# Weight scale setup: power of two taken on one partition before the broadcast, bf16 broadcast matmul, renumbered scale steps

A Trainium2 kernel in raw Bass, reviewed for correctness before it was run.

## The reference

~~~python
import numpy as np
import jax
import jax.numpy as jnp
def _softmax(x, axis=-1):
    return jax.nn.softmax(x, axis=axis)
def _gelu(x):
    return jax.nn.gelu(x, approximate=True)
def _silu(x):
    return jax.nn.silu(x)
def _sigmoid(x):
    return jax.nn.sigmoid(x)
def _layernorm(x, axis=-1, eps=1e-05):
    m = jnp.mean(x, axis=axis, keepdims=True)
    v = jnp.var(x, axis=axis, keepdims=True)
    return (x - m) / jnp.sqrt(v + eps)
def _scatter_add(tgt, idx, src, axis=0):
    return tgt.at[idx].add(src)
def _segment_sum(src, seg, n):
    return jax.ops.segment_sum(src, seg, n)
kernel_name = 'mk_adj_preln_d1_adj_r2_e262c9'
def setup_inputs(seed: int=0):
    np.random.seed(seed)
    _w = jnp.asarray
    def _rec_inputs():
        import jax
        import jax.numpy as jnp
        _gk = jax.random.key(seed)
        x = -0.0002422 + 1 * jax.random.normal(jax.random.fold_in(_gk, 1), (64, 128, 512), jnp.float32)
        _w = (1.0 + jnp.arange(128, dtype=jnp.float32)) ** (-0.5)
        _w = _w / _w.mean()
        _pij = jnp.clip(0.03125 * _w[:, None] * _w[None, :], 0.0, 1.0)
        _a = jax.random.uniform(jax.random.fold_in(_gk, 2), (64, 128, 128)) < _pij
        adj = _a.astype(jnp.int32)
        return (x, adj)
    x, adj = _rec_inputs()
    def _L0_gnn_setup():
        import jax, jax.numpy as jnp
        import numpy as np
        IN_DIM = 512
        OUT_DIM = 512
        BATCH = 128
        NUM_OBJS = 100
        key = jax.random.key(seed)
        k1, k2, k3, k4, k5 = jax.random.split(key, 5)
        stdv = 1.0 / np.sqrt(OUT_DIM)
        feature = jax.random.normal(k1, (BATCH, NUM_OBJS, IN_DIM), dtype=jnp.float32)
        graph = jax.random.randint(k2, (BATCH, NUM_OBJS, NUM_OBJS), 0, 2, dtype=jnp.int32)
        weight = jax.random.uniform(k3, (IN_DIM, OUT_DIM), dtype=jnp.float32, minval=-stdv, maxval=stdv)
        wq = jax.random.uniform(k4, (IN_DIM, OUT_DIM), dtype=jnp.float32, minval=-stdv, maxval=stdv)
        wk = jax.random.uniform(k5, (IN_DIM, OUT_DIM), dtype=jnp.float32, minval=-stdv, maxval=stdv)
        return {'feature': feature, 'graph': graph, 'weight': weight, 'wq': wq, 'wk': wk}
    _L0_gnn_all = _L0_gnn_setup()
    _L0_gnn_in = {k: v for k, v in _L0_gnn_all.items() if k in ('weight', 'wq', 'wk')}
    del _L0_gnn_all
    return {'x': x, 'adj': adj, 'L0_gnn_weight': _L0_gnn_in['weight'], 'L0_gnn_wq': _L0_gnn_in['wq'], 'L0_gnn_wk': _L0_gnn_in['wk']}
def reference(x, adj, L0_gnn_weight, L0_gnn_wq, L0_gnn_wk):
    import jax
    import jax.numpy as jnp
    def _L0_gnn_ref(feature, graph, weight, wq, wk):
        import jax, jax.numpy as jnp
        import numpy as np
        IN_DIM = 512
        OUT_DIM = 512
        BATCH = 128
        NUM_OBJS = 100
        output = jnp.einsum('bni,io->bno', feature, weight)
        q = jnp.einsum('bni,io->bno', feature, wq)
        k = jnp.einsum('bni,io->bno', feature, wk)
        alpha = jnp.einsum('bno,bmo->bnm', q, k)
        alpha = jnp.maximum(alpha, 0.0) * (graph != 0).astype(alpha.dtype)
        alpha = jax.nn.softmax(alpha, axis=1)
        return jnp.einsum('bnm,bmo->bno', alpha, output)
    h = jnp.maximum(_layernorm(x, axis=-1), 0.0)
    x = x + _L0_gnn_ref(h, adj, L0_gnn_weight, L0_gnn_wq, L0_gnn_wk)
    return x
_drawn_inputs = setup_inputs
def setup_inputs(seed=0):
    import zlib
    import numpy as np
    out = dict(_drawn_inputs(seed))
    spreads = {}
    factors = {}
    for name, (base, spread) in spreads.items():
        noise = np.random.default_rng([zlib.crc32(name.encode()), seed]).standard_normal(out[name].shape)
        drawn = base * np.exp(spread * noise) if base else spread * noise
        out[name] = jnp.asarray(drawn.astype(out[name].dtype))
    for name, factor in factors.items():
        out[name] = (out[name] * factor).astype(out[name].dtype)
    return out
~~~

## The kernel before

This version passed the check below.

Parts that the change does not touch are left out, as marked.

~~~python
import concourse.bass as bass
from concourse import mybir
from contextlib import ExitStack
def graph_attention_kernel(nc, x, adj, weight, wq, wk, out):
    F32, F16, BF16, I32 = mybir.dt.float32, mybir.dt.float16, mybir.dt.bfloat16, mybir.dt.int32
    ALU = mybir.AluOpType
    ACT = mybir.ActivationFunctionType
    AX = mybir.AxisListType
    B, N, D = x.shape
    K = D // N
    GB = 4
    G = B // GB
    HG, HD, HK = GB // 2, D // 2, K // 2
    UNROLL = 4
    LAST = G - 1
    FIRST = 2
    LOOPED = FIRST + 1
    TURNS = (LAST - 2 - LOOPED) // UNROLL
    REST = range(LOOPED + TURNS * UNROLL, LAST)
    SCALE_STEPS = 12
    KEY_SCALED, QUERY_SCALED, M_SCALED, W_SCALED = 3, 6, 7, 11
    W_SHIFT = 12
    WARM = 6
    PARTS = (2, 3)
    EPS = 1e-5
    H_SCALE = 2.0 ** 10
    W_TOP = 2.0 ** 13
    T_SCALE = 2.0 ** 15 / (H_SCALE * D * W_TOP)
    P_SCALE = 2.0 ** 14
    EXP_MASK = 0x7F800000
    INV_BITS = float(0x7F000000)
    assert N == 128 and D == 512 and B % GB == 0 and TURNS > 1 and len(REST) >= 2 and LAST % 2
    def later(g):
        return not (isinstance(g, int) and g == 0)
    S1, S2, S3, S4 = range(4)
    T1, T2, T3, T4 = range(4)
    N_P1, N_P5, N_P2, N_P6, N_P7, N_P3, N_P4 = range(1, 8)
    OPERANDS = {N_P1: ((0, 0), (0, 0)), N_P2: ((0, 1), (1, 0)), N_P3: (S4, (1, 1)), N_P4: ((1, 1), T4),
                N_P5: (S1, T1), N_P6: (S2, T2), N_P7: (S3, T3)}
    def made(g, n):
        return 7 * g + (n - 7 * FIRST)
    def made_v(g, n):
        if isinstance(g, int) and g == LAST and n in (N_P2, N_P6):
            n = N_P2 + N_P6 - n
        return made(g, n)
# ... lines 46 to 55 left out
    with ctx:
        def sb(name, shape, dt):
            return ctx.enter_context(nc.sbuf_tensor(name, shape, dt))
        def pb(name, shape, dt):
            return ctx.enter_context(nc.psum_tensor(name, shape, dt))
        def sem(name):
            return ctx.enter_context(nc.semaphore(name))
        x_sb = sb("x_sb", [N, UNROLL, GB, D], F32)
        adj_sb = sb("adj_sb", [N, 2, GB, N], I32)
        mask = sb("mask", [N, 2, GB, N], BF16)
        maskT = sb("maskT", [N, 2, GB, N], BF16)
# ... lines 67 to 76 left out
        spare = sb("spare", [N, 4, HG, HD], F32)
        last_out, last_p32 = s32[:, 0].rearrange("p a b -> p (a b)"), s32[:, 1].rearrange("p a (b n) -> p (a b) n", n=N)
        p5_t, p5_v, c22_t, c22_v = (spare[:, k].rearrange("p a b -> p (a b)") for k in range(4))
        w_sb = sb("w_sb", [N, K, D], F32)
        wt32 = sb("wt32", [N, 4, HK, HD], F32)
        w_hi = sb("w_hi", [N, K, D], F16)
        w_lo = sb("w_lo", [N, K, D], F16)
        m_hi = sb("m_hi", [N, K, D], F16)
        m_lo = sb("m_lo", [N, K, D], F16)
        wt_hi = sb("wt_hi", [N, 4, HK, HD], F16)
        wt_lo = sb("wt_lo", [N, 4, HK, HD], F16)
        mt_hi = sb("mt_hi", [N, 4, HK, HD], F16)
        mt_lo = sb("mt_lo", [N, 4, HK, HD], F16)
        wq_sb = hn_hi[:, 1].rearrange("p a d -> p (a d)").bitcast(F32).rearrange("p (k d) -> p k d", k=K)
        wk_sb = hn_lo[:, 1].rearrange("p a d -> p (a d)").bitcast(F32).rearrange("p (k d) -> p k d", k=K)
        wqT = hT_hi[:, 1].rearrange("p a k n -> p (a k n)").bitcast(F32).rearrange("p (k r n) -> p k r n", k=K, r=K)
        wkT = hT_lo[:, 1].rearrange("p a k n -> p (a k n)").bitcast(F32).rearrange("p (k r n) -> p k r n", k=K, r=K)
        wk_hi, wk_lo = hn_lo[:, 1, 0:K], hn_lo[:, 1, K:2 * K]
        wk_scaled = spare[:, 0:3].rearrange("p k a d -> p k (a d)")
        wq_hi, wq_lo = (t[:, 0:2].rearrange("p f a d -> p f (a d)").rearrange("p f (k n) -> p f k n", k=K)
                        for t in (mt_hi, mt_lo))
        m32 = x_sb[:, 3]
        mt32 = spare
        ident = sb("ident", [N, N], F32)
        ones = sb("ones", [1, N], F32)
        top_col = sb("top_col", [1, 3], F32)
        w_max = sb("w_max", [N, 3, K], F32)
        w_top = sb("w_top", [N, 3], F32)
        w_top2 = sb("w_top2", [N, 3], F32)
        pow2 = sb("pow2", [N, 3], F32)
        scale_of = sb("scale_of", [N, 3], F32)
        m_scale = sb("m_scale", [N, 1], F32)
        s_unscale = sb("s_unscale", [N, 1], F32)
        out_unscale = sb("out_unscale", [N, 1], F32)
        raw_stats = sb("raw_stats", [N, GB, 6], F32)
        mean_var = sb("mean_var", [N, GB, 2], F32)
        eps = sb("eps", [N, GB], F32)
        minus_one = sb("minus_one", [N, GB], F32)
        minus_half = sb("minus_half", [N, GB], F32)
        h_scale = sb("h_scale", [N, GB], F32)
        inv_std = sb("inv_std", [N, GB], F32)
        var_eps = sb("var_eps", [N, GB], F32)
        neg_mean = sb("neg_mean", [N, GB], F32)
        rstd = sb("rstd", [N, GB], F32)
        shift = sb("shift", [N, GB], F32)
        W, QUERY, KEY = range(3)
        w_scale, key_scale, query_scale = (scale_of[:, i:i + 1] for i in (W, KEY, QUERY))
        m_factor = W_TOP / (4 * D)
        M_BACK = m_factor / 2.0 ** (2 * W_SHIFT)
        row_max = sb("row_max", [N, GB], F32)
        shift_max = sb("shift_max", [N, GB], F32)
        alpha = sb("alpha", [N, GB, N], F32)
        exps = sb("exps", [N, GB, N], F32)
# ... lines 130 to 137 left out
        TA, TB, TE, VA, VB, VE, FREE = range(7)
        M_BANK = [bank[k][:] for k in range(K)]
# ... lines 140 to 142 left out
            return [bank[k][:] for k in ((TB, TE, TA, FREE) if g == 1 else (VB, VE, FREE, TA))]
        def out_bank(g):
            if isinstance(g, int) and g == 0:
                return [bank[VB][:], bank[VE][:], bank[VA][:], s_flat]
            if isinstance(g, int) and g == LAST:
                return [bank[TB][:], bank[TE][:], bank[TA][:], bank[FREE][:]]
            return [bank[FREE][:], s_flat, bank[TA][:], bank[FREE][:]]
        last_half = [bank[FREE][:, :HD], s_flat[:, :HD]]
        wT_bank = [bank[k][:].rearrange("p (k n) -> p k n", k=K) for k in (VB, VE, VA, TE)]
        top_bank = bank[FREE]
        x0_loaded = [sem(f"x0_loaded{k}") for k in range(2)]
        x_loaded = [sem(f"x_loaded{s}") for s in range(UNROLL)]
        adj_loaded = [sem(f"adj_loaded{s}") for s in range(2)]
        stored = [sem(f"stored{s}") for s in range(UNROLL)]
        w_loaded = [sem(f"w_loaded{k}") for k in range(2)]
        wq_loaded = [sem(f"wq_loaded{r}") for r in range(K)]
        wk_loaded = [sem(f"wk_loaded{r}") for r in range(K)]
        ident_zeroed = sem("ident_zeroed")
        alpha_zeroed = sem("alpha_zeroed")
        consts_made = sem("consts_made")
        ident_made = sem("ident_made")
        top_step = sem("top_step")
        top_filled = sem("top_filled")
        w_maxed = sem("w_maxed")
        scale_step = sem("scale_step")
        w_hi_made = sem("w_hi_made")
        w_split = sem("w_split")
        wt_summed = sem("wt_summed")
        wt_hi_made = sem("wt_hi_made")
        wt_split = sem("wt_split")
        wkT_filled = sem("wkT_filled")
        wqT_filled = sem("wqT_filled")
        wkT_copied = sem("wkT_copied")
        wk_scaled_made = sem("wk_scaled_made")
        wk_hi_made = sem("wk_hi_made")
        wk_lo_pool = sem("wk_lo_pool")
        wk_lo_vec = sem("wk_lo_vec")
        wq_hi_made = sem("wq_hi_made")
        wq_lo_made = sem("wq_lo_made")
        wqT_copied = sem("wqT_copied")
        m_filled = sem("m_filled")
        m_copied = sem("m_copied")
        m_hi_made = sem("m_hi_made")
        m_split = sem("m_split")
        mt_summed = sem("mt_summed")
        mt_hi_made = sem("mt_hi_made")
        mt_split = sem("mt_split")
        whole_v = sem("whole_v")
        whole_t = sem("whole_t")
# ... lines 192 to 329 left out
        def _(pool):
# ... lines 331 to 334 left out
            nc.gpsimd.memset(h_scale[:], H_SCALE).then_inc(consts_made, 1)
            nc.gpsimd.memset(ones[:], 1.0).then_inc(consts_made, 1)
            pool.wait_ge(ident_zeroed, 1)
            nc.gpsimd.affine_select(out=ident[:], in_=ident[:], compare_op=ALU.not_equal, fill=1.0, base=0,
                                    pattern=[[-1, N]], channel_multiplier=1).then_inc(ident_made, 1)
            def first_scales(g, f):
# ... lines 341 to 344 left out
                nc.gpsimd.tensor_tensor(var_eps[:, c], mean_var[:, c, 1], eps[:, c], ALU.add).then_inc(ln_step, 1)
                nc.gpsimd.tensor_tensor(neg_mean[:, c], mean_var[:, c, 0], minus_one[:, c], ALU.mult).then_inc(ln_step, 1)
                pool.wait_ge(ln_step, n + 2)
                nc.gpsimd.tensor_tensor(inv_std[:, c], var_eps[:, c], minus_half[:, c], ALU.pow).then_inc(ln_step, 1)
                pool.wait_ge(ln_step, n + 3)
                nc.gpsimd.tensor_tensor(rstd[:, c], inv_std[:, c], h_scale[:, c], ALU.mult).then_inc(ln_step, 1)
                pool.wait_ge(ln_step, n + 4)
                nc.gpsimd.tensor_tensor(shift[:, c], neg_mean[:, c], rstd[:, c], ALU.mult).then_inc(rstd_made, 1)
            def layernorm_scales(g):
                pool.wait_ge(meanvar_made, GB * g + GB)
                pool.wait_ge(h_made, GB * g)
                nc.gpsimd.tensor_tensor(var_eps[:], mean_var[:, :, 1], eps[:], ALU.add).then_inc(ln_step, 1)
                nc.gpsimd.tensor_tensor(neg_mean[:], mean_var[:, :, 0], minus_one[:], ALU.mult).then_inc(ln_step, 1)
                pool.wait_ge(ln_step, 4 * g + 10)
                nc.gpsimd.tensor_tensor(inv_std[:], var_eps[:], minus_half[:], ALU.pow).then_inc(ln_step, 1)
                pool.wait_ge(ln_step, 4 * g + 11)
                nc.gpsimd.tensor_tensor(rstd[:], inv_std[:], h_scale[:], ALU.mult).then_inc(ln_step, 1)
                pool.wait_ge(ln_step, 4 * g + 12)
                nc.gpsimd.tensor_tensor(shift[:], neg_mean[:], rstd[:], ALU.mult).then_inc(rstd_made, 1)
            def lo_of_h(g, s, b):
                pool.wait_ge(h_hi_made, GB * g + b + 1)
# ... lines 366 to 384 left out
            def sums_of_h(g, s):
# ... lines 386 to 392 left out
                sum_s4(g)
            def lows_of_sums(g, s, scales=None, scales_at=None):
                for n, f in enumerate((S1, S3, S2, S4)):
                    if n == scales_at:
# ... lines 397 to 454 left out
            nc.gpsimd.tensor_tensor(last_p32, exps[:], row_inv[:].unsqueeze(2).to_broadcast([N, GB, N]),
                                    ALU.mult).then_inc(last_p, 1)
            pool.wait_ge(out_filled, GB * LAST)
            pool.wait_ge(last_p, 1)
# ... lines 459 to 467 left out
        def _(act):
# ... lines 469 to 564 left out
            def hi_of_last_p(g, graphs):
                act.wait_ge(inv_made, g + 1)
                act.wait_ge(out_filled, GB * g)
                for b in graphs:
                    nc.scalar.activation(p_hi[:, b], exps[:, b], ACT.Copy, scale=row_inv[:, b:b + 1]).then_inc(p_hi_made, 1)
            def period(i, j, nxt2=True):
                g = i * UNROLL + j
                s2 = (j + 2) % UNROLL
# ... lines 573 to 624 left out
            nc.scalar.activation(wqT[:, :, 1], wT_bank[1], ACT.Copy).then_inc(wqT_copied, 1)
            act.wait_ge(scale_step, KEY_SCALED)
            act.wait_ge(wkT_copied, K)
            for k in range(K):
# ... lines 629 to 633 left out
            def hi_of_wq(r):
                act.wait_ge(wqT_filled, r + 1)
                act.wait_ge(scale_step, QUERY_SCALED)
                nc.scalar.activation(wq_hi[:, r - 2], wT_bank[r % 2], ACT.Copy, scale=query_scale).then_inc(wq_hi_made, 1)
            for r in PARTS:
# ... lines 639 to 644 left out
            def copy_m(k):
                act.wait_ge(m_split, k + 1)
                nc.scalar.activation(m32[:, k], M_BANK[k], ACT.Copy,
                                     scale=m_scale[:] if k not in PARTS else M_BACK).then_inc(m_copied, 1)
            act.wait_ge(scale_step, W_SCALED)
            for k in range(K):
                nc.scalar.activation(w_hi[:, k], w_sb[:, k], ACT.Copy, scale=w_scale).then_inc(w_hi_made, 1)
# ... lines 652 to 747 left out
        def _(vec):
# ... lines 749 to 760 left out
            def lo_of_t(g, n, src, p, q):
                vec.wait_ge(t_hi, 4 * g + n + 1)
                nc.vector.scalar_tensor_tensor(t_quadrant(tT_lo, p, q), src.rearrange("p (c b n) -> p c b n", c=HK, b=HG),
                                               T_SCALE, t_quadrant(tT_hi, p, q), ALU.mult, ALU.subtract).then_inc(t_split, 1)
            def lo_of_v(g, n, src, p, q):
                vec.wait_ge(v_hi_made, 4 * g + n + 1)
                nc.vector.scalar_tensor_tensor(v_quadrant(v_lo, p, q), src.rearrange("p (b d) -> p b d", b=HG),
                                               T_SCALE, v_quadrant(v_hi, p, q), ALU.mult, ALU.subtract).then_inc(v_split, 1)
            def sum_x_t(g):
                vec.wait_ge(t_filled, made(g, N_P6))
# ... lines 771 to 782 left out
            def make_mask(g, s, loads):
                vec.wait_ge(adj_loaded[s], 16 * loads)
                if not isinstance(g, int) or g > 1:
                    vec.wait_ge(maskT_landed[s], 16 * (loads - 1))
                nc.vector.tensor_scalar(mask[:, s], adj_sb[:, s], 0.0, None, ALU.not_equal).then_inc(mask_made, 1)
            def softmax_shift(g, s, loads):
                vec.wait_ge(scores_filled, g + 1)
# ... lines 790 to 792 left out
                nc.vector.scalar_tensor_tensor(alpha[:], s_bank[:], 0.0, maskT[:, s], ALU.max,
                                               ALU.mult).then_inc(scores_read, 1)
                vec.wait_ge(scores_read, g + 1)
                nc.vector.tensor_reduce(row_max[:], alpha[:], AX.X, ALU.max).then_inc(max_found, 1)
                vec.wait_ge(max_found, g + 1)
                nc.vector.tensor_scalar(shift_max[:], row_max[:], s_unscale[:], -1.0, ALU.mult,
                                        ALU.mult).then_inc(shift_made, 1)
            def softmax_sum(g):
                vec.wait_ge(exp_made, GB * g + GB)
                nc.vector.tensor_scalar(row_sum_s[:], row_sum[:], 1.0 / P_SCALE, None,
                                        ALU.mult).then_inc(sum_scaled, 1)
                vec.wait_ge(sum_scaled, g + 1)
                if later(g):
                    vec.wait_ge(p_made, g)
                nc.vector.reciprocal(row_inv[:], row_sum_s[:]).then_inc(inv_made, 1)
            def probabilities(g):
                vec.wait_ge(inv_made, g + 1)
                nc.vector.tensor_tensor(exps[:], exps[:], row_inv[:].unsqueeze(2).to_broadcast([N, GB, N]),
                                        ALU.mult).then_inc(p_made, 1)
            def lo_of_p(g):
                vec.wait_ge(p_hi_made, GB * g + GB)
                nc.vector.tensor_tensor(p_lo[:], exps[:], p_hi[:], ALU.subtract).then_inc(p_split, GB)
            def residual(g, s, b):
                vec.wait_ge(out_filled, GB * g + b + 1)
                nc.vector.scalar_tensor_tensor(x_sb[:, s, b], out_bank(g)[b], out_unscale[:], x_sb[:, s, b],
                                               ALU.mult, ALU.add).then_inc(out_read, 1)
            def lo_of_whole_v(g, b):
                vec.wait_ge(v_hi_made, GB * g + b + 1)
                nc.vector.scalar_tensor_tensor(v_lo[:, b], v_bank(g)[b], T_SCALE, v_hi[:, b], ALU.mult,
                                               ALU.subtract).then_inc(v_split, 1)
            def lo_of_whole_t(g, c):
                vec.wait_ge(t_hi, K * g + c + 1)
                nc.vector.scalar_tensor_tensor(tT_lo[:, c], t_bank(g)[c].rearrange("p (b n) -> p b n", b=GB), T_SCALE,
                                               tT_hi[:, c], ALU.mult, ALU.subtract).then_inc(t_split, 1)
            def lo_of_mt(f):
                vec.wait_ge(mt_hi_made, f + 1)
                nc.vector.tensor_tensor(mt_lo[:, f], mt32[:, f], mt_hi[:, f], ALU.subtract).then_inc(mt_split, 1)
            def period(i, j, nxt=True, nxt2=True):
                g = i * UNROLL + j
                def stats2(b):
# ... lines 833 to 886 left out
                lo_of_v(g, 1, c22_v, 1, 1)
                lo_of_v(g, 2, bank[VE][:], 0, 1)
                lo_of_v(g, 3, bank[VB][:], 1, 0)
            def stats_first(b):
                if b % HG == 0:
                    vec.wait_ge(x0_loaded[b // HG], 16)
                nc.vector.bn_stats(raw_stats[:, b], x_sb[:, 0, b]).then_inc(stats_taken, 1)
                vec.wait_ge(stats_taken, b + 1)
                mean_variance(0, b)
            def stats_all(g, s, b):
                stats(g, s, 1, b)
                vec.wait_ge(stats_taken, GB * g + b + 1)
                mean_variance(g, b)
            def lo_of_wt(f):
                vec.wait_ge(wt_hi_made, f + 1)
                nc.vector.scalar_tensor_tensor(wt_lo[:, f], wt32[:, f], w_scale, wt_hi[:, f], ALU.mult,
                                               ALU.subtract).then_inc(wt_split, 1)
            def weight_max(w, dst):
                nc.vector.tensor_reduce(dst, w, AX.X, ALU.max, apply_absolute_value=True).then_inc(w_maxed, 1)
            nc.vector.memset(alpha[:, 0:2], 0.0).then_inc(alpha_zeroed, 1)
            def top(i):
                nc.vector.tensor_reduce(w_top[:, i:i + 1], w_max[:, i], AX.X, ALU.max).then_inc(top_step, 1)
            def top_row(i, n):
                vec.wait_ge(top_filled, 2 * n + 1)
                nc.vector.tensor_reduce(top_col[:, i:i + 1], top_bank[0:1, 0:N], AX.X, ALU.max).then_inc(top_step, 1)
            def power(i, n, steps):
                vec.wait_ge(top_filled, 2 * n + 2)
                nc.vector.tensor_scalar(w_top2[:, i:i + 1], top_bank[:, N:N + 1], 2.0 ** -60, 2.0 ** 60, ALU.max,
                                        ALU.min).then_inc(scale_step, 1)
                vec.wait_ge(scale_step, steps + 1)
                nc.vector.tensor_scalar(pow2[:, i:i + 1].bitcast(I32), w_top2[:, i:i + 1].bitcast(I32), EXP_MASK, None,
                                        ALU.bitwise_and).then_inc(scale_step, 1)
                vec.wait_ge(scale_step, steps + 2)
                nc.vector.tensor_scalar(scale_of[:, i:i + 1].bitcast(I32), pow2[:, i:i + 1].bitcast(I32), -1.0,
                                        INV_BITS + W_SHIFT * 2.0 ** 23, ALU.mult, ALU.add).then_inc(scale_step, 1)
            def key_max(r):
                vec.wait_ge(wk_loaded[r], 16)
                weight_max(wk_sb[:, r], w_max[:, KEY, r:r + 1])
            def query_max(r):
                vec.wait_ge(wq_loaded[r], 16)
                weight_max(wq_sb[:, r], w_max[:, QUERY, r:r + 1])
            def lo_of_wq(r):
                vec.wait_ge(wq_hi_made, r - PARTS[0] + 1)
                nc.vector.scalar_tensor_tensor(wq_lo[:, r - 2], wT_bank[r % 2], query_scale, wq_hi[:, r - 2], ALU.mult,
                                               ALU.subtract).then_inc(wq_lo_made, 1)
            def lo_of_wk(k):
                vec.wait_ge(wk_hi_made, k + 1)
                nc.vector.scalar_tensor_tensor(wk_lo[:, k], wkT[:, k].rearrange("p r n -> p (r n)"), key_scale, wk_hi[:, k],
                                               ALU.mult, ALU.subtract).then_inc(wk_lo_vec, 1)
            for r in range(K):
                key_max(r)
            vec.wait_ge(w_maxed, K)
            top(KEY)
            query_max(0)
            top_row(KEY, 0)
            query_max(1)
            power(KEY, 0, 0)
            query_max(2)
            query_max(3)
            vec.wait_ge(w_maxed, 2 * K)
            top(QUERY)
            stats_first(0)
            stats_first(1)
            top_row(QUERY, 1)
            power(QUERY, 1, KEY_SCALED)
            stats_first(2)
            stats_first(3)
            vec.wait_ge(scale_step, QUERY_SCALED)
            nc.vector.scalar_tensor_tensor(m_scale[:], key_scale, M_BACK, query_scale, ALU.mult, ALU.mult).then_inc(scale_step, 1)
            nc.vector.scalar_tensor_tensor(s_unscale[:], pow2[:, QUERY:QUERY + 1], 1.0 / (H_SCALE ** 2 * T_SCALE * m_factor),
                                           pow2[:, KEY:KEY + 1], ALU.mult, ALU.mult).then_inc(scale_step, 1)
            for k in range(2):
                vec.wait_ge(w_loaded[k], 16)
                weight_max(w_sb[:, HK * k:HK * (k + 1)], w_max[:, W, HK * k:HK * (k + 1)])
            vec.wait_ge(w_maxed, 2 * K + 2)
            top(W)
            lo_of_wq(PARTS[0])
            top_row(W, 2)
            for r in PARTS[1:]:
                lo_of_wq(r)
            power(W, 2, M_SCALED + 1)
            lo_of_wk(3)
            for k in range(K):
                vec.wait_ge(w_hi_made, k + 1)
                nc.vector.scalar_tensor_tensor(w_lo[:, k], w_sb[:, k], w_scale, w_hi[:, k], ALU.mult,
                                               ALU.subtract).then_inc(w_split, 1)
            nc.vector.tensor_scalar(out_unscale[:], pow2[:, W:W + 1], 1.0 / (P_SCALE * H_SCALE * T_SCALE * 2.0 ** W_SHIFT), None,
                                    ALU.mult).then_inc(scale_step, 1)
            stats_all(1, 1, 0)
            stats_all(1, 1, 1)
            for k in range(K):
                vec.wait_ge(m_hi_made, k + 1)
                nc.vector.scalar_tensor_tensor(m_lo[:, k], M_BANK[k], m_scale[:] if k not in PARTS else M_BACK, m_hi[:, k], ALU.mult,
                                               ALU.subtract).then_inc(m_split, 1)
            stats_all(1, 1, 2)
            stats_all(1, 1, 3)
            make_mask(0, 0, 1)
            make_mask(1, 1, 1)
            for b in range(GB):
                stats_all(2, 2, b)
            lo_of_whole_t(0, 0)
            lo_of_whole_v(0, 0)
            lo_of_whole_v(0, 1)
            lo_of_whole_t(0, 1)
            lo_of_whole_v(0, 2)
# ... lines 992 to 995 left out
            lo_of_whole_v(0, 3)
            vec.wait_ge(scale_step, SCALE_STEPS)
            softmax_shift(0, 0, 1)
            lo_of_wt(2)
# ... lines 1000 to 1044 left out
            for r in range(HG):
                vec.wait_ge(v_hi_made, 4 * LAST + 2)
                nc.vector.scalar_tensor_tensor(v_lo[:, r, HD:], bank[VE][:, r * HD:(r + 1) * HD], T_SCALE,
                                               v_hi[:, r, HD:], ALU.mult, ALU.subtract).then_inc(v_split, 1)
            lo_of_v(LAST, 2, c22_v, 1, 1)
            for r in range(HG):
                vec.wait_ge(v_hi_made, 4 * LAST + 4)
                nc.vector.scalar_tensor_tensor(v_lo[:, HG + r, :HD], bank[VB][:, r * HD:(r + 1) * HD], T_SCALE,
                                               v_hi[:, HG + r, :HD], ALU.mult, ALU.subtract).then_inc(v_split, 1)
            for b in (0, 2):
                residual(LAST, LAST % UNROLL, b)
            for f in range(2):
                vec.wait_ge(out_filled, B + f)
                o = x_sb[:, LAST % UNROLL, GB - 1, HD * f:HD * (f + 1)]
                nc.vector.scalar_tensor_tensor(o, last_half[f], out_unscale[:], o,
                                               ALU.mult, ALU.add).then_inc(out_read, 1)
        @block.tensor
        def _(pe):
            def left(part, s, a):
# ... lines 1064 to 1070 left out
            def product_t(s, n, dst, first):
# ... lines 1072 to 1074 left out
                for c in range(HK):
                    o = dst[:, c * HD:(c + 1) * HD].rearrange("p (b n) -> p b n", b=HG)
                    cols = slice(c * N, (c + 1) * N)
                    for k in range(HK):
                        nc.tensor.matmul(o, bh[:, k, cols], ah[:, :, k], start=first and c == 0 and k == 0, stop=False,
                                         skip_group_check=True)
                        nc.tensor.matmul(o, bh[:, k, cols], al[:, :, k], start=False, stop=False, skip_group_check=True)
                        last = nc.tensor.matmul(o, bl[:, k, cols], ah[:, :, k], start=False, stop=k == HK - 1,
                                                skip_group_check=True)
                last.then_inc(t_filled, 1)
            def product_v(s, n, dst, first):
# ... lines 1086 to 1088 left out
                for r in range(HG):
                    o = dst[:, r * HD:(r + 1) * HD]
                    for k in range(HK):
                        nc.tensor.matmul(o, ah[:, r, k], bh[:, k], start=first and r == 0 and k == 0, stop=False,
                                         skip_group_check=True)
                        nc.tensor.matmul(o, ah[:, r, k], bl[:, k], start=False, stop=False, skip_group_check=True)
                        last = nc.tensor.matmul(o, al[:, r, k], bh[:, k], start=False, stop=k == HK - 1,
                                                skip_group_check=True)
                last.then_inc(v_filled, 1)
            def scores(g, s, quadrants=True):
                for b in range(GB):
                    if b % HG == 0:
                        pe.wait_ge(t_split, 4 * g + (3 if quadrants and b == 0 else 4))
                    o = s_bank[:, b]
                    for k in range(K):
                        nc.tensor.matmul(o, hT_hi[:, s, b, k], tT_hi[:, k, b], start=k == 0, stop=False)
                        nc.tensor.matmul(o, hT_hi[:, s, b, k], tT_lo[:, k, b], start=False, stop=False)
                        last = nc.tensor.matmul(o, hT_lo[:, s, b, k], tT_hi[:, k, b], start=False, stop=k == K - 1)
                last.then_inc(scores_filled, 1)
            def product_out(g, b):
                dst = out_bank(g)[b]
                nc.tensor.matmul(dst, p_hi[:, b], v_hi[:, b], start=True, stop=False)
                nc.tensor.matmul(dst, p_hi[:, b], v_lo[:, b], start=False, stop=False)
                nc.tensor.matmul(dst, p_lo[:, b], v_hi[:, b], start=False, stop=True).then_inc(out_filled, 1)
            def outs(g):
                pe.wait_ge(p_split, GB * g + 1)
# ... lines 1115 to 1127 left out
            def period(i, j):
# ... lines 1129 to 1131 left out
                if g == FIRST:
                    pe.wait_ge(v_split, GB + HG + 1)
                product_t(s, N_P1, bank[TA][:], True)
                if g == FIRST:
                    product_v(s, N_P1, bank[VA][:], True)
                pe.wait_ge(sT_landed[s], 2 * 16 * sum_turn(i, j))
                if g == FIRST:
                    pe.wait_ge(v_split, GB + HG)
                first_use(g, mt_split, T1)
                product_t(s, N_P5, bank[TE][:], True)
                if g > FIRST:
                    pe.wait_ge(v_split, 4 * g)
                    product_v(s, N_P1, bank[VA][:], True)
                first_use(g, wt_split, T1)
                product_v(s, N_P5, bank[VE][:], True)
                pe.wait_ge(t_copied, done(g, 1))
                product_t(s, N_P2, bank[TA][:], False)
# ... lines 1149 to 1173 left out
            def transpose_wk(r):
                pe.wait_ge(wk_loaded[r], 16)
                for k in range(K):
                    last = nc.tensor.transpose(wT_bank[r][:, k], wk_sb[:, r, k * N:(k + 1) * N], ident[:])
                last.then_inc(wkT_filled, 1)
            def transpose_wq(r):
                pe.wait_ge(wq_loaded[r], 16)
                if r < 2:
                    pe.wait_ge(wkT_copied, r + 1)
                else:
                    pe.wait_ge(wqT_copied, r)
                for k in range(K):
                    last = nc.tensor.transpose(wT_bank[r % 2][:, k], wq_sb[:, r, k * N:(k + 1) * N], ident[:])
                last.then_inc(wqT_filled, 1)
            def product_m(c, ks=range(K)):
                pe.wait_ge(wkT_copied, K)
                for k in ks:
                    if c > 0 or k % HK == 0:
                        pe.wait_ge(wqT_copied, c + 2 if c > 0 else k // HK + 1)
                    last = nc.tensor.matmul(M_BANK[c], wqT[:, k, c], wkT[:, k], start=k == 0,
                                            stop=k == K - 1)
                if k == K - 1:
                    last.then_inc(m_filled, 1)
            def spread_top(i, n):
                pe.wait_ge(top_step, 2 * n + 1)
                nc.tensor.transpose(top_bank[0:1, 0:N], w_top[:, i:i + 1], ident[:]).then_inc(top_filled, 1)
            def spread_row(i, n):
                pe.wait_ge(top_step, 2 * n + 2)
                pe.wait_ge(consts_made, 5)
                nc.tensor.matmul(top_bank[:, N:N + 1], ones[:], top_col[:, i:i + 1], start=True, stop=True).then_inc(top_filled, 1)
            def scaled_m(c, left, right, k, start=False, stop=False):
                mm = nc.tensor.matmul(M_BANK[c], left[:, c - 2, k], right[:, k], start=start, stop=stop)
                if stop:
                    mm.then_inc(m_filled, 1)
            def first_v(b, left, right, k, start=False, stop=False):
                mm = nc.tensor.matmul(v_bank(0)[b], left[:, 0, b, k], right[:, k], start=start, stop=stop)
                if stop:
                    mm.then_inc(whole_v, 1)
            def whole_product_v(g, b):
                s, dst = g % 2, v_bank(g)[b]
                for k in range(K):
                    nc.tensor.matmul(dst, hT_hi[:, s, b, k], w_hi[:, k], start=k == 0, stop=False)
                    nc.tensor.matmul(dst, hT_hi[:, s, b, k], w_lo[:, k], start=False, stop=False)
                    last = nc.tensor.matmul(dst, hT_lo[:, s, b, k], w_hi[:, k], start=False, stop=k == K - 1)
                last.then_inc(whole_v, 1)
            def whole_product_t(g, c):
                s, cols = g % 2, slice(c * N, (c + 1) * N)
                for k in range(K):
                    nc.tensor.matmul(t_bank(g)[c], m_hi[:, k, cols], hT_hi[:, s, 0:GB, k], start=k == 0, stop=False)
                    nc.tensor.matmul(t_bank(g)[c], m_hi[:, k, cols], hT_lo[:, s, 0:GB, k], start=False, stop=False)
                    last = nc.tensor.matmul(t_bank(g)[c], m_lo[:, k, cols], hT_hi[:, s, 0:GB, k], start=False,
                                            stop=k == K - 1)
                last.then_inc(whole_t, 1)
            pe.wait_ge(alpha_zeroed, 1)
            zeros = alpha[:, 0:HG].rearrange("p b n -> p (b n)").bitcast(F16)
            for k in range(WARM):
                nc.tensor.matmul(top_bank[:], zeros[:, :N], zeros, start=True, stop=True)
            pe.wait_ge(ident_made, 1)
            for r in range(K):
                transpose_wk(r)
            transpose_wq(0)
            spread_top(KEY, 0)
            transpose_wq(1)
            spread_row(KEY, 0)
            product_m(0, range(K - 1))
            spread_top(QUERY, 1)
            product_m(0, range(K - 1, K))
            transpose_wq(2)
            transpose_wq(3)
            spread_row(QUERY, 1)
            for c in range(1, PARTS[0]):
                product_m(c)
# ... lines 1246 to 1262 left out
            for c in PARTS:
                scaled_m(c, wq_hi, wk_lo, 3, stop=True)
            pe.wait_ge(hT0_hi_landed[0], 16)
            for k in range(K):
# ... lines 1267 to 1307 left out
            for b in range(GB):
                pe.wait_ge(t_split, K + min(b + 1 + b // HG, GB))
                whole_product_v(1, b)
            pe.wait_ge(out_read, GB)
# ... lines 1312 to 1315 left out
            pe.wait_ge(hT_landed[s], 2 * 16 * turns)
            product_t(s, N_P1, bank[TA][:], True)
            pe.wait_ge(sT_landed[s], 2 * 16 * sum_turns)
            product_t(s, N_P5, bank[TE][:], True)
            pe.wait_ge(v_split, GB * LAST)
            product_v(s, N_P1, bank[VA][:], True)
# ... lines 1322 to 1342 left out
            for b in range(GB):
                pe.wait_ge(p_split, GB * LAST + max(b + 1, HG))
                pe.wait_ge(v_split, GB * LAST + (2, 3, 5, 6)[b])
                if b < GB - 1:
                    product_out(LAST, b)
            for f in range(2):
                dst, cols = last_half[f], slice(HD * f, HD * (f + 1))
                nc.tensor.matmul(dst, p_hi[:, b], v_hi[:, b, cols], start=True, stop=False)
                nc.tensor.matmul(dst, p_hi[:, b], v_lo[:, b, cols], start=False, stop=False)
                nc.tensor.matmul(dst, p_lo[:, b], v_hi[:, b, cols], start=False, stop=True).then_inc(out_filled, 1)
_INS = ["x", "adj", "L0_gnn_weight", "L0_gnn_wq", "L0_gnn_wk"]
def kernel(**inputs):
# ... lines 1355 to 1360 left out
    for name in _INS:
        a = _np.ascontiguousarray(inputs[name])
        arrays[f"in_{name}"] = a
        args.append(nc.dram_tensor(f"in_{name}", a.shape, _mybir.dt.from_np(a.dtype), kind="ExternalInput").ap())
    shape = inputs["x"].shape
    args.append(nc.dram_tensor("out_h", shape, _mybir.dt.float32, kind="ExternalOutput").ap())
# ... lines 1367 to 1370 left out
~~~

## The change

The setup derives one power-of-two scale for each of the three weight matrices from its largest magnitude. This version clamps the maximum and masks its exponent on a single partition, before the value is spread over 128 partitions. A power of two is exact in bf16, so the spreading matmul can use a bf16 `ones` and the upper half of the fp32 word instead of fp32 operands. After the broadcast only two independent Vector operations remain, `scale_of` first so that its consumers start early, then `pow2`; the `scale_step` constants are renumbered to match.

~~~diff
--- before.py
+++ after.py
@@ -16,10 +16,10 @@
     FIRST = 2
     LOOPED = FIRST + 1
     TURNS = (LAST - 2 - LOOPED) // UNROLL
     REST = range(LOOPED + TURNS * UNROLL, LAST)
-    SCALE_STEPS = 12
-    KEY_SCALED, QUERY_SCALED, M_SCALED, W_SCALED = 3, 6, 7, 11
+    SCALE_STEPS = 9
+    KEY_SCALED, QUERY_SCALED, M_SCALED, W_SCALED = 1, 3, 5, 7
     W_SHIFT = 12
     WARM = 6
     PARTS = (2, 3)
     EPS = 1e-5
@@ -97,13 +97,14 @@
                         for t in (mt_hi, mt_lo))
         m32 = x_sb[:, 3]
         mt32 = spare
         ident = sb("ident", [N, N], F32)
-        ones = sb("ones", [1, N], F32)
+        ones = sb("ones", [1, N], BF16)
         top_col = sb("top_col", [1, 3], F32)
+        top_col2 = sb("top_col2", [1, 3], F32)
+        top_pow = sb("top_pow", [1, 3], F32)
         w_max = sb("w_max", [N, 3, K], F32)
         w_top = sb("w_top", [N, 3], F32)
-        w_top2 = sb("w_top2", [N, 3], F32)
         pow2 = sb("pow2", [N, 3], F32)
         scale_of = sb("scale_of", [N, 3], F32)
         m_scale = sb("m_scale", [N, 1], F32)
         s_unscale = sb("s_unscale", [N, 1], F32)
@@ -163,8 +164,9 @@
         ident_made = sem("ident_made")
         top_step = sem("top_step")
         top_filled = sem("top_filled")
         w_maxed = sem("w_maxed")
+        row_step = sem("row_step")
         scale_step = sem("scale_step")
         w_hi_made = sem("w_hi_made")
         w_split = sem("w_split")
         wt_summed = sem("wt_summed")
@@ -907,19 +909,20 @@
             def top(i):
                 nc.vector.tensor_reduce(w_top[:, i:i + 1], w_max[:, i], AX.X, ALU.max).then_inc(top_step, 1)
             def top_row(i, n):
                 vec.wait_ge(top_filled, 2 * n + 1)
-                nc.vector.tensor_reduce(top_col[:, i:i + 1], top_bank[0:1, 0:N], AX.X, ALU.max).then_inc(top_step, 1)
-            def power(i, n, steps):
+                nc.vector.tensor_reduce(top_col[:, i:i + 1], top_bank[0:1, 0:N], AX.X, ALU.max).then_inc(row_step, 1)
+                vec.wait_ge(row_step, 2 * n + 1)
+                nc.vector.tensor_scalar(top_col2[:, i:i + 1], top_col[:, i:i + 1], 2.0 ** -60, 2.0 ** 60, ALU.max,
+                                        ALU.min).then_inc(row_step, 1)
+                vec.wait_ge(row_step, 2 * n + 2)
+                nc.vector.tensor_scalar(top_pow[:, i:i + 1].bitcast(I32), top_col2[:, i:i + 1].bitcast(I32), EXP_MASK, None,
+                                        ALU.bitwise_and).then_inc(top_step, 1)
+            def power(i, n):
                 vec.wait_ge(top_filled, 2 * n + 2)
-                nc.vector.tensor_scalar(w_top2[:, i:i + 1], top_bank[:, N:N + 1], 2.0 ** -60, 2.0 ** 60, ALU.max,
-                                        ALU.min).then_inc(scale_step, 1)
-                vec.wait_ge(scale_step, steps + 1)
-                nc.vector.tensor_scalar(pow2[:, i:i + 1].bitcast(I32), w_top2[:, i:i + 1].bitcast(I32), EXP_MASK, None,
-                                        ALU.bitwise_and).then_inc(scale_step, 1)
-                vec.wait_ge(scale_step, steps + 2)
-                nc.vector.tensor_scalar(scale_of[:, i:i + 1].bitcast(I32), pow2[:, i:i + 1].bitcast(I32), -1.0,
+                nc.vector.tensor_scalar(scale_of[:, i:i + 1].bitcast(I32), top_bank[:, N:N + 1].bitcast(I32), -1.0,
                                         INV_BITS + W_SHIFT * 2.0 ** 23, ALU.mult, ALU.add).then_inc(scale_step, 1)
+                nc.vector.tensor_scalar(pow2[:, i:i + 1], top_bank[:, N:N + 1], 1.0, None, ALU.mult).then_inc(scale_step, 1)
             def key_max(r):
                 vec.wait_ge(wk_loaded[r], 16)
                 weight_max(wk_sb[:, r], w_max[:, KEY, r:r + 1])
             def query_max(r):
@@ -939,20 +942,20 @@
             top(KEY)
             query_max(0)
             top_row(KEY, 0)
             query_max(1)
-            power(KEY, 0, 0)
+            power(KEY, 0)
             query_max(2)
             query_max(3)
             vec.wait_ge(w_maxed, 2 * K)
             top(QUERY)
             stats_first(0)
             stats_first(1)
             top_row(QUERY, 1)
-            power(QUERY, 1, KEY_SCALED)
+            power(QUERY, 1)
             stats_first(2)
             stats_first(3)
-            vec.wait_ge(scale_step, QUERY_SCALED)
+            vec.wait_ge(scale_step, QUERY_SCALED + 1)
             nc.vector.scalar_tensor_tensor(m_scale[:], key_scale, M_BACK, query_scale, ALU.mult, ALU.mult).then_inc(scale_step, 1)
             nc.vector.scalar_tensor_tensor(s_unscale[:], pow2[:, QUERY:QUERY + 1], 1.0 / (H_SCALE ** 2 * T_SCALE * m_factor),
                                            pow2[:, KEY:KEY + 1], ALU.mult, ALU.mult).then_inc(scale_step, 1)
             for k in range(2):
@@ -963,9 +966,9 @@
             lo_of_wq(PARTS[0])
             top_row(W, 2)
             for r in PARTS[1:]:
                 lo_of_wq(r)
-            power(W, 2, M_SCALED + 1)
+            power(W, 2)
             lo_of_wk(3)
             for k in range(K):
                 vec.wait_ge(w_hi_made, k + 1)
                 nc.vector.scalar_tensor_tensor(w_lo[:, k], w_sb[:, k], w_scale, w_hi[:, k], ALU.mult,
@@ -1199,9 +1202,10 @@
                 nc.tensor.transpose(top_bank[0:1, 0:N], w_top[:, i:i + 1], ident[:]).then_inc(top_filled, 1)
             def spread_row(i, n):
                 pe.wait_ge(top_step, 2 * n + 2)
                 pe.wait_ge(consts_made, 5)
-                nc.tensor.matmul(top_bank[:, N:N + 1], ones[:], top_col[:, i:i + 1], start=True, stop=True).then_inc(top_filled, 1)
+                nc.tensor.matmul(top_bank[:, N:N + 1], ones[:], top_pow[:, i:i + 1].bitcast(BF16)[:, 1:2], start=True,
+                                 stop=True).then_inc(top_filled, 1)
             def scaled_m(c, left, right, k, start=False, stop=False):
                 mm = nc.tensor.matmul(M_BANK[c], left[:, c - 2, k], right[:, k], start=start, stop=stop)
                 if stop:
                     mm.then_inc(m_filled, 1)
~~~

## The check

The check is the build for the chip, then a run in the instruction-level simulator with its race detector on. The run must end, and the outputs must be finite and agree with the reference within bounds. The ways it can end:

A. it passes
B. a data race: two accesses to the same memory (SBUF, PSUM or DRAM) that nothing orders, a PSUM bank conflict among them
C. a semaphore race: a wait that different increments can meet, or an increment or clear that is not ordered with a wait and can change what the wait sees
D. deadlock or hang: instructions wait on each other for ever, whether the build finds the cycle, the simulator stops, or the run times out
E. NaN or inf turns up in an output or on the way
F. wrong values: finite, but they differ from the reference by more than the check allows
G. a read of memory that was never written or still holds another tile's data, or an access out of bounds
H. the build refuses the kernel: no space, an operand or instruction that the hardware rules do not allow, or a check of the builder such as low-precision accumulation
I. the chip stops the program with an error

## The review, before the run

**scale_step counts.** Each `power` now increments twice. The order is KEY `scale_of` 1, `pow2` 2; QUERY 3, 4; `m_scale` 5; `s_unscale` 6; W `scale_of` 7, `pow2` 8; `out_unscale` 9. `KEY_SCALED, QUERY_SCALED, M_SCALED, W_SCALED = 1, 3, 5, 7` and `SCALE_STEPS = 9` agree. All increments come from Vector in order, as `m_scale` and `s_unscale` already did. No wait can hang.

**row_step and top_step.** `row_step` goes 1,2 / 3,4 / 5,6 against waits `2 * n + 1` and `2 * n + 2`. `top_step` still gets two increments per matrix, and the second is now on the mask that writes `top_pow`. `pe.wait_ge(top_step, 2 * n + 2)` therefore orders the matmul after the bytes it reads. The PE/Vector order is unchanged, so there is no new cycle.

**top_bank reuse.** Both operations in `power` now read the bank.
- For KEY, `top(QUERY)` follows them on Vector after a wait on `w_maxed`, and its increment gates the next transpose.
- For QUERY, the wait on `QUERY_SCALED + 1` covers the second read.
- For W, the bank is FREE, which is also `v_bank(0)[2]`. `W_SCALED` alone would not cover the `pow2` read. The PE first runs the `wk_lo` products for block 3, which need `lo_of_wk(3)`, issued on Vector after `pow2`. The PE wait itself is in lines not shown.

**Numerics and layout.** The clamp to 2^-60..2^60 keeps the exponent in bf16 range. Element `[:, 1:2]` of the bf16 view is the high half, and 1.0 times a power of two is exact. Reading the result as I32 gives a multiple of 2^23, so the fp32 arithmetic for `scale_of` is exact. The 2-byte offset is legal for bf16. `top_col2` and `top_pow` are written before use. SBUF use does not grow, because `ones` shrinks by 256 bytes.

**Reads of scale_of.** `m_scale` and `s_unscale` follow the wait for 4. `w_lo` waits on `w_hi_made`, which ACT produces only after step 7. These are safe.

**Read of pow2[:, W] by out_unscale: the place that deserves the least trust.** Formerly `power(W, ...)` waited on `steps + 2` after writing `pow2`, so Vector itself had seen that write complete. That wait is gone, and W's `pow2` is now step 8, the last instruction of `power`.

The waits Vector executes between this write and `nc.vector.tensor_scalar(out_unscale[:], pow2[:, W:W + 1], ...)` are these:
- `wk_hi_made` in `lo_of_wk(3)`, which concerns the key split and needs only `KEY_SCALED`.
- `w_hi_made` 1 to 4, set by ACT after `act.wait_ge(scale_step, W_SCALED)`, which is step 7.

Neither chain reaches step 8. `vec.wait_ge(scale_step, SCALE_STEPS)` comes much later and is itself met by `out_unscale`. The QUERY side got `QUERY_SCALED + 1` for exactly this dependency; the W side has no `W_SCALED + 1`.

It is a read after write on one engine with no semaphore between. The Trainium skill's "VectorE: DVE Perf Modes" says queue order on Vector does not make such a read safe without a semaphore. It also says one intervening Vector operation hides the effect on silicon, and five stand here, so the values would probably be right. A detector that orders same-engine accesses only through waits would still report the pair. The visible same-engine dependencies on Vector in the version before all carry waits, even with instructions in between, such as the one before `m_scale`. The remaining doubt is whether the detector accepts the distance.

Minor: `.bitcast(BF16)` on a one-element slice could be refused, but similar bitcasts on slices already build.

Chances: A 0.34, B 0.57, C 0.02, D 0.01, E 0.01, F 0.02, G 0.01, H 0.02, I 0.00.
Forecast: B.

## The result

The version failed with a data race.

~~~text
RaceCondition: Single-core race (core 0)
READ(pow2) without proper synchronization with prior op WRITE(pow2) which is DVE instruction #41, but this READ is only synchronized with DVE instructions through #40.
Prior Instruction I-2110 : DVE TensorScalarPtr out=[dt.float32@pow2_set:[[3, 128], [1, 1]]] in=[dt.float32@bank6_set+128:[[512, 128], [1, 1]], 1] op0=AluOpType.mult reverse0=False op1=AluOpType.bypass reverse1=False apply_transpose=False is_tensor_scalar_addr=False is_scalar_tensor_tensor=False is_tensor_tensor_scan=False negate_second_output=False  update:S[scale_step]++1
Current Instruction I-2121 : DVE TensorScalarPtr out=[dt.float32@out_unscale_set:[[1, 128], [1, 1]]] in=[dt.float32@pow2_set:[[3, 128], [1, 1]], 0.0000019073486328125] op0=AluOpType.mult reverse0=False op1=AluOpType.bypass reverse1=False apply_transpose=False is_tensor_scalar_addr=False is_scalar_tensor_tensor=False is_tensor_tensor_scan=False negate_second_output=False  update:S[scale_step]++1
~~~

## The repair

A later version passed the same check. Against the failing version:

~~~diff
--- before.py
+++ after.py
@@ -967,18 +967,19 @@
             top_row(W, 2)
             for r in PARTS[1:]:
                 lo_of_wq(r)
             power(W, 2)
             lo_of_wk(3)
             for k in range(K):
                 vec.wait_ge(w_hi_made, k + 1)
                 nc.vector.scalar_tensor_tensor(w_lo[:, k], w_sb[:, k], w_scale, w_hi[:, k], ALU.mult,
                                                ALU.subtract).then_inc(w_split, 1)
+            vec.wait_ge(scale_step, W_SCALED + 1)
             nc.vector.tensor_scalar(out_unscale[:], pow2[:, W:W + 1], 1.0 / (P_SCALE * H_SCALE * T_SCALE * 2.0 ** W_SHIFT), None,
                                     ALU.mult).then_inc(scale_step, 1)
             stats_all(1, 1, 0)
             stats_all(1, 1, 1)
             for k in range(K):
                 vec.wait_ge(m_hi_made, k + 1)
                 nc.vector.scalar_tensor_tensor(m_lo[:, k], M_BANK[k], m_scale[:] if k not in PARTS else M_BACK, m_hi[:, k], ALU.mult,
                                                ALU.subtract).then_inc(m_split, 1)
             stats_all(1, 1, 2)
~~~

## Why

The fault lies between the second line of the new `power` and the read of `pow2` for `out_unscale`. For W, `power(W, 2)` makes step 7 of `scale_step` with `scale_of` and step 8 with `nc.vector.tensor_scalar(pow2[:, i:i + 1], top_bank[:, N:N + 1], 1.0, None, ALU.mult).then_inc(scale_step, 1)`. The later `nc.vector.tensor_scalar(out_unscale[:], pow2[:, W:W + 1], ...)` reads that column, and nothing makes Vector wait for step 8.

Two kinds of wait stand between write and read. `lo_of_wk(3)` waits on `wk_hi_made`, which concerns the key split. The `w_lo` loop waits on `w_hi_made`, which ACT raises after `act.wait_ge(scale_step, W_SCALED)`, that is, after step 7. Through that chain Vector knows that `scale_of` is written, and nothing later than that.

The tool's numbers say the same. Counting Vector instructions from the `alpha` memset as 1, with `mean_variance` (body left out) taken as one instruction:
- 1 to 16 run from the memset to `top(QUERY)`, with `top_row` counted as three and `power` as two.
- 17 to 31 run from `stats_first(0)` to `s_unscale`.
- 32 to 34 are the two W maxima and `top(W)`.
- 35 is the first `lo_of_wq`, 36 to 38 are `top_row(W, 2)`, and 39 is the second `lo_of_wq`.
- 40 is W's `scale_of` and 41 is W's `pow2`.

So "only synchronized with DVE instructions through #40" is the knowledge carried by `w_hi_made`, and #41 is the `pow2` write. The operands agree. The write reads `bank6_set+128`, which is `bank[FREE]` at column `N`. The read multiplies by 2^-19, which is the `out_unscale` factor.

In the passing version `power` wrote `pow2`, then ran `vec.wait_ge(scale_step, steps + 2)`, because `scale_of` was computed from `pow2`. For W that was a wait for 10, the `pow2` step. The wait was written for `scale_of`, but it also covered the read by `out_unscale`. That read had a second cover through `w_hi_made`, because ACT then waited for a `W_SCALED` of 11, a step that came after the `pow2` step. The change computes `scale_of` straight from the bank, so the wait had no purpose left inside `power` and went. The change also puts `pow2` behind `scale_of`, so the wait for `W_SCALED`, now 7, no longer reaches the `pow2` step. The distant reader lost both covers. On the QUERY side the cover was restored by `vec.wait_ge(scale_step, QUERY_SCALED + 1)`, and `s_unscale` was not the read reported.

The repair is one line, `vec.wait_ge(scale_step, W_SCALED + 1)`, just before the read. Eight increments come before `out_unscale`: two each for KEY, QUERY and W, plus `m_scale` and `s_unscale`. The value 8 is therefore reached only once `pow2` is complete, and it is always reached, so the wait cannot hang. It is a real ordering of write before read, so it cures the fault rather than silencing the check.

The rest of the change stayed as it was, and the repaired version passed. The renumbered constants, `row_step`, the bf16 broadcast, the integer read of PSUM and the reuse of `top_bank` therefore needed no further change for the check to pass. Swapping the two lines of `power` and waiting inside it would delay `scale_of`, and would also need `KEY_SCALED`, `QUERY_SCALED` and `W_SCALED` moved to 2, 4 and 8 and the wait before `m_scale` changed from `QUERY_SCALED + 1` to `QUERY_SCALED`; this is not run.

## On a chip

The Trainium skill's "VectorE: DVE Perf Modes" says that order on the Vector engine does not make a read after write safe without a semaphore. It also reports that one intervening Vector operation removed the stale read, and five stand here (`lo_of_wk(3)` and four `w_lo`). Stale values are therefore unlikely on a chip but not excluded by any guarantee; no chip run is shown.

## The review in hindsight

The review was right about the letter, the pair of instructions and the missing wait. The step that decided it was to list every wait Vector executes between the write and the read and to ask which `scale_step` value each one proves: "Neither chain reaches step 8." Comparing with the QUERY side, which has `QUERY_SCALED + 1`, made the omission plain, and `W_SCALED + 1` is the wait the repair added.

Its remaining doubt, whether five Vector operations in between would satisfy the detector, was answered by the run: they do not. The review kept what the chip would probably do apart from what the check orders, and so did not let likely-correct values carry the forecast to A. No real flaw shows in the part that decided the matter.

## What to carry to other kernels

When a change removes a wait because its nearest consumer no longer needs it, list every later reader of the buffer that the wait covered, on the same engine as well. For each reader, find the wait that proves the increment attached to the write (for a compute write, a later compute increment of the same engine or an explicit drain serves too); a wait for the increment before it proves nothing about that write. Operations in between on the same engine did not count as ordering for the race detector here. When two results of which one was computed from the other become independent or change order, check that each reader's wait reaches the step of the result it reads.
